# A change to a kernel

A Trainium2 kernel in Tile for eight cores. Each change is traced through the code before it is run; then its result is given, and at the end why.

## The inputs

From the reference program:

~~~python
kernel_name = 'mk_xattn_ffn_d1_seqx_r4_f427bd'
~~~

The reference program's inputs, by name, type and shape, before any split over the cores:

~~~text
x: bfloat16 [16, 128, 256]
ctx_1024: bfloat16 [16, 128, 256]
L0_xattn_wq: bfloat16 [256, 256]
L0_xattn_bq: bfloat16 [256]
L0_xattn_wk: bfloat16 [256, 256]
L0_xattn_bk: bfloat16 [256]
L0_xattn_wv: bfloat16 [256, 256]
L0_xattn_bv: bfloat16 [256]
L0_ffn_Wg: bfloat16 [256, 8]
L0_ffn_bg: bfloat16 [8]
L0_ffn_W1: bfloat16 [8, 256, 1024]
L0_ffn_b1: bfloat16 [8, 1024]
L0_ffn_W2: bfloat16 [8, 1024, 256]
L0_ffn_b2: bfloat16 [8, 256]
~~~

## The kernel

This version passes the check below.

~~~python
import contextlib
import concourse.bass as bass
import concourse.tile as tile
from concourse import mybir
from concourse.libnrt import (
    PhysicalAddress,
    get_dma_mask_from_physical,
    logical_to_physical_core_id,
)
F32 = mybir.dt.float32
BF16 = mybir.dt.bfloat16
I32 = mybir.dt.int32
U32 = mybir.dt.uint32
ALU = mybir.AluOpType
ACT = mybir.ActivationFunctionType
AX = mybir.AxisListType
ENG = mybir.EngineType
NE = 8
WIN = 256
def input_shard_spec():
    cores = ("core_a", "core_b", "hbm")
    return {"x": (cores, None, None), "ctx_1024": (cores, None, None)}
def kernel(tc, ins, outs):
    nc = tc.nc
    out = outs[0]
    x_d, ctx_d = ins["x"], ins["ctx_1024"]
    nosync = mybir.DependencyInfo(
        mybir.DependencyClass.NoSync, mybir.DependencyReason.DATA
    )
    def after(inst, dep):
        tc.add_manual_dep(inst.ins, dep.ins.name, nosync, reason="shape register")
    with contextlib.ExitStack() as st:
        cst = st.enter_context(tc.sbuf_pool(name="cst", bufs=1))
        wrk = st.enter_context(tc.sbuf_pool(name="wrk", bufs=1))
        st.enter_context(tc.manual_schedule(engines={ENG.PE, ENG.Activation, ENG.DVE}))
        def sb(shape, dt, name):
            return cst.tile(shape, dt, name=name)
        def tmp(shape, name, dt=F32):
            return wrk.tile(shape, dt, name=name)
        kpn = "(k p) n -> p k n"
        x_sb = sb([128, 2, 256], BF16, "x_sb")
        nc.sync.dma_start(x_sb[:], x_d[:, :, :].rearrange("b t d -> t b d"))
        c_sb = sb([128, 2, 256], BF16, "c_sb")
        nc.scalar.dma_start(c_sb[:], ctx_d[:, :, :].rearrange("b t d -> t b d"))
        wkn = sb([128, 2, 256], BF16, "wkn")
        nc.sync.dma_start(wkn[:], ins["L0_xattn_wk"][:, :].rearrange(kpn, p=128))
        wqn = sb([128, 2, 256], BF16, "wqn")
        nc.scalar.dma_start(wqn[:], ins["L0_xattn_wq"][:, :].rearrange(kpn, p=128))
        nc.scalar.preload_act_table(ACT.Exp)
        wv = sb([128, 2, 256], BF16, "wv")
        nc.sync.dma_start(wv[:], ins["L0_xattn_wv"][:, :].rearrange(kpn, p=128))
        bv_b = sb([128, 256], BF16, "bv_b")
        nc.sync.dma_start(bv_b[:], ins["L0_xattn_bv"][:].partition_broadcast(128))
        wg_bf = sb([128, 2, 8], BF16, "wg_bf")
        nc.scalar.dma_start(wg_bf[:], ins["L0_ffn_Wg"][:, :].rearrange(kpn, p=128))
        bg_b = sb([128, 8], BF16, "bg_b")
        nc.sync.dma_start(bg_b[:], ins["L0_ffn_bg"][:].partition_broadcast(128))
        b1n = sb([128, 128], BF16, "b1n")
        nc.scalar.dma_start(
            b1n[0:64, :], ins["L0_ffn_b1"][:, :].rearrange("e (a p) -> (e a) p", p=128)
        )
        w1 = [sb([128, 2, 1024], BF16, f"w1_{e}") for e in range(NE)]
        w2 = [sb([128, 8, 256], BF16, f"w2_{e}") for e in range(NE)]
        for e in range(NE):
            nc.sync.dma_start(w1[e][:], ins["L0_ffn_W1"][e, :, :].rearrange(kpn, p=128))
        for e in range(NE):
            nc.sync.dma_start(w2[e][:], ins["L0_ffn_W2"][e, :, :].rearrange(kpn, p=128))
        ident = sb([128, 128], BF16, "ident")
        nc.gpsimd.memset(ident[:], 0.0)
        nc.gpsimd.affine_select(
            out=ident[:], in_=ident[:], compare_op=ALU.not_equal, fill=1.0, base=0,
            pattern=[[-1, 128]], channel_multiplier=1,
        )
        bqrow = sb([128, 16, 32], BF16, "bqrow")
        nc.vector.memset(bqrow[:], 0.0)
        nc.gpsimd.dma_start(
            bqrow[0:1, :, 0:16], ins["L0_xattn_bq"][:].rearrange("(o h d) -> o h d", o=1, d=16)
        )
        wk = sb([128, 2, 16, 32], BF16, "wk")
        wq = sb([128, 2, 16, 32], BF16, "wq")
        nc.vector.memset(wk[:], 0.0)
        nc.vector.memset(wq[:], 0.0)
        ones = sb([128, 128], BF16, "ones")
        nc.vector.memset(ones[:], 1.0)
        negm = [sb([128, 4, 32], BF16, f"negm{b}") for b in range(2)]
        for b in range(2):
            nc.vector.memset(negm[b][:], 0.0)
        mhalf = sb([128, 2], F32, "mhalf")
        nc.gpsimd.memset(mhalf[:], -0.5)
        v_sb = sb([128, 2, 16, 17], BF16, "v_sb")
        nc.gpsimd.memset(v_sb[:, :, :, 16:17], 1.0)
        selm = sb([128, 4, 4], BF16, "selm")
        nc.gpsimd.memset(selm[:], 0.0)
        nc.gpsimd.affine_select(
            out=selm[:], in_=selm[:], compare_op=ALU.not_equal, fill=1.0, base=0,
            pattern=[[-32, 4], [-1, 4]], channel_multiplier=1,
        )
        x1 = sb([128, 2, 256], F32, "x1")
        cT = sb([128, 2, 256], BF16, "cT")
        xT = sb([128, 2, 256], BF16, "xT")
        kT = sb([128, 2, 4, 128], BF16, "kT")
        qT = sb([128, 2, 4, 128], BF16, "qT")
        xn = sb([128, 2, 256], BF16, "xn")
        mT = sb([128, 2, 128], BF16, "mT")
        pT = sb([128, 2, 4, 4, 128], BF16, "pT")
        x1T = sb([128, 2, 2, 128], F32, "x1T")
        x2 = sb([128, 2, 256], BF16, "x2")
        lg = sb([128, 2, 8], F32, "lg")
        mask = sb([128, 2, 8], BF16, "mask")
        mx = sb([128, 2, 8], F32, "mx")
        mi = sb([128, 2, 8], U32, "mi")
        wgc = sb([128, 2, 8], F32, "wgc")
        hv = "p k (h d) -> p k h d"
        def bs(b):
            return slice(b * 128, (b + 1) * 128)
        with tc.psum_pool(name="pa", bufs=1, reuse_waits="tile") as pa:
            nbuf = {"a": 4, "b": 2, "m": 2}
            def bank(tag, dt=F32):
                n = 512 if dt == F32 else 1024
                return pa.tile([128, n], dt, name="bank" + tag, tag=tag, bufs=nbuf[tag])
            def keep_busy(tile_, n):
                for _ in range(n):
                    nc.tensor.matmul(
                        tile_[:], lhsT=wk[:, 0, 0:4, :].rearrange("p h d -> p (h d)"),
                        rhs=wk[:, 0, :, :].rearrange("p h d -> p (h d)"), start=True, stop=True,
                    )
            keep_busy(bank("b"), 4)
            mva = sb([128, 2, 2], F32, "mva")
            rsa = sb([128, 2], F32, "rsa")
            s6 = [tmp([128, 6], f"as{b}") for b in range(2)]
            for b in range(2):
                nc.vector.bn_stats(s6[b][:], x_sb[:, b, :])
            vea = tmp([128, 2], "vea")
            for b in range(2):
                nc.vector.bn_aggr(mva[:, b, :], s6[b][:])
            nc.vector.tensor_scalar(vea[:], mva[:, :, 1], 1e-5, None, op0=ALU.add)
            nc.gpsimd.tensor_tensor(rsa[:], vea[:], mhalf[:], op=ALU.pow)
            nc.vector.tensor_copy(wk[:, :, :, 0:16], wkn[:].rearrange(hv, d=16))
            nc.vector.tensor_copy(wq[:, :, :, 0:16], wqn[:].rearrange(hv, d=16))
            identf = sb([128, 128], F32, "identf")
            nc.gpsimd.tensor_copy(identf[:], ident[:])
            xb = sb([128, 2, 256], F32, "xb")
            nc.gpsimd.tensor_tensor(
                xb[:], x_sb[:], bv_b[:, None, :].to_broadcast([128, 2, 256]), op=ALU.add
            )
            utri = sb([128, 128], BF16, "utri")
            nc.gpsimd.memset(utri[:], 0.0)
            nc.gpsimd.affine_select(
                out=utri[:], in_=utri[:], compare_op=ALU.is_gt, fill=1.0, base=0,
                pattern=[[-1, 128]], channel_multiplier=1,
            )
            iota = dict(allow_small_or_imprecise_dtypes=True)
            io8 = sb([128, 8], F32, "io8")
            nc.gpsimd.iota(io8[:], pattern=[[1, 8]], base=0, channel_multiplier=0, **iota)
            io1 = sb([128, 256], BF16, "io1")
            nc.gpsimd.iota(io1[:], pattern=[[1, 256]], base=1, channel_multiplier=0, **iota)
            pm = sb([128, 2, 8, 256], BF16, "pm")
            nc.gpsimd.memset(pm[:, 0, :, 128:256], 0.0)
            nc.gpsimd.memset(b1n[64:128, :], 0.0)
            ios = sb([128, 512], BF16, "ios")
            nc.gpsimd.iota(ios[:], pattern=[[1, 512]], base=-256, channel_multiplier=0, **iota)
            iot = sb([128, 2], F32, "iot")
            nc.gpsimd.iota(iot[:], pattern=[[128, 2]], base=1, channel_multiplier=1, **iota)
            cwb = sb([128, 2, 128], BF16, "cwb")
            nc.gpsimd.memset(cwb[:], 0.0)
            b2t = sb([128, 256], BF16, "b2t")
            nc.gpsimd.memset(b2t[:], 0.0)
            nc.gpsimd.dma_start(b2t[0:8, :], ins["L0_ffn_b2"][:, :])
            every = [sb([128, 7, 256], BF16, f"every{b}") for b in range(2)]
            tpc = bank("m", BF16)
            tpcv = tpc[:, 0:512].rearrange("p (k n) -> p k n", k=2)
            for b in range(2):
                for k in range(2):
                    nc.tensor.transpose(
                        tpcv[:, k, bs(b)], c_sb[:, b, k * 128:(k + 1) * 128], ident[:]
                    )
            nc.scalar.copy(cT[:], tpcv)
            def proj(w, g, k):
                return w[:, k, 4 * g:4 * g + 4, :].rearrange("p h d -> p (h d)")
            def keys(b, ps, groups):
                for g in groups:
                    for k in range(2):
                        nc.tensor.matmul(
                            ps[:, g * 128:(g + 1) * 128], lhsT=proj(wk, g, k), rhs=cT[:, k, bs(b)],
                            start=k == 0, stop=k == 1,
                        )
            def normed(b):
                nc.vector.tensor_scalar(
                    xn[:, b, :], x_sb[:, b, :], mva[:, b, 0:1], rsa[:, b:b + 1],
                    op0=ALU.subtract, op1=ALU.mult,
                )
            def flip(b):
                tp = bank("m", BF16)
                for k in range(2):
                    nc.tensor.transpose(
                        tp[:, k * 128:(k + 1) * 128], xn[:, b, k * 128:(k + 1) * 128], ident[:]
                    )
                nc.vector.tensor_copy(
                    xT[:, :, bs(b)], tp[:, 0:256].rearrange("p (k n) -> p k n", k=2)
                )
            def queries(b):
                ps = bank("b")
                for g in range(4):
                    o = ps[:, g * 128:(g + 1) * 128]
                    nc.tensor.matmul(
                        o, lhsT=bqrow[:, 4 * g:4 * g + 4, :].rearrange("p h d -> p (h d)"),
                        rhs=ones[:], start=True, stop=False,
                    )
                    for k in range(2):
                        nc.tensor.matmul(
                            o, lhsT=proj(wq, g, k), rhs=xT[:, k, bs(b)], start=False, stop=k == 1
                        )
                nc.scalar.mul(qT[:, b, :, :], ps[:].rearrange("p (g n) -> p g n", g=4), 0.25)
            def scores(b, tags):
                sbk = [bank(t) for t in tags]
                for g in range(4):
                    for j in range(4):
                        r = slice(32 * j, 32 * j + 16)
                        nc.tensor.matmul(
                            sbk[j][:, g * 128:(g + 1) * 128], lhsT=qT[r, b, g, :], rhs=kT[r, b, g, :],
                            start=True, stop=True,
                        )
                return sbk
            def maxes(b, sbk):
                for j in range(4):
                    nc.vector.tensor_reduce(
                        negm[b][:, j, 0:4], sbk[j][:].rearrange("p (g n) -> p g n", g=4),
                        axis=AX.X, op=ALU.max, negate=True,
                    )
            def flip_max(b, tag):
                tp = bank(tag, BF16)
                nc.tensor.transpose(
                    tp[:, 0:128], negm[b][:].rearrange("p a c -> p (a c)"), ident[:]
                )
                (nc.scalar.copy if b == 0 else nc.vector.tensor_copy)(mT[:, b, :], tp[:, 0:128])
            def shifted(b, tags):
                tbk = [bank(t) for t in tags]
                for g in range(4):
                    for j in range(4):
                        r = slice(32 * j, 32 * j + 16)
                        rr = slice(32 * j, 32 * j + 32)
                        o = tbk[j][:, g * 128:(g + 1) * 128]
                        nc.tensor.matmul(
                            o, lhsT=selm[rr, j, g:g + 1].to_broadcast([32, 128]), rhs=mT[rr, b, :],
                            start=True, stop=False,
                        )
                        nc.tensor.matmul(
                            o, lhsT=kT[r, b, g, :], rhs=qT[r, b, g, :], start=False, stop=True
                        )
                return tbk
            def exps(b, tbk):
                for j in range(4):
                    nc.scalar.activation(
                        pT[:, b, j, :, :], tbk[j][:].rearrange("p (g n) -> p g n", g=4), ACT.Exp
                    )
            def values(b, warm):
                po = bank("a")
                pov = po[:, 0:272].rearrange("p (h d) -> p h d", h=16)
                wb = bank("a")
                for j in range(4):
                    keep_busy(wb, warm)
                    for g in range(4):
                        nc.tensor.matmul(
                            pov[:, 4 * g + j, :], lhsT=pT[:, b, j, g, :],
                            rhs=v_sb[:, b, 4 * g + j, :], start=True, stop=True,
                        )
                return pov
            mvf = sb([128, 2, 2], F32, "mvf")
            rsf = sb([128, 2], F32, "rsf")
            def residual(b, pov):
                rd = tmp([128, 16], f"rd{b}")
                nc.vector.reciprocal(rd[:], pov[:, :, 16])
                at = tmp([128, 16, 16], f"at{b}")
                nc.vector.tensor_tensor(
                    at[:], pov[:, :, 0:16], rd[:, :, None].to_broadcast([128, 16, 16]), op=ALU.mult
                )
                nc.vector.tensor_tensor(
                    x1[:, b, :], at[:].rearrange("p h d -> p (h d)"), xb[:, b, :], op=ALU.add
                )
                f6 = tmp([128, 6], f"fs{b}")
                nc.vector.bn_stats(f6[:], x1[:, b, :])
                nc.vector.bn_aggr(mvf[:, b, :], f6[:])
                ve = tmp([128, 1], f"fve{b}")
                nc.vector.tensor_scalar(ve[:], mvf[:, b, 1:2], 1e-5, None, op0=ALU.add)
                nc.gpsimd.tensor_tensor(rsf[:, b:b + 1], ve[:], mhalf[:, 0:1], op=ALU.pow)
            def gate_flip(b):
                xp = bank("a")
                for k in range(2):
                    nc.tensor.transpose(
                        xp[:, k * 128:(k + 1) * 128], x1[:, b, k * 128:(k + 1) * 128], identf[:]
                    )
                (nc.vector.tensor_copy if b == 0 else nc.scalar.copy)(
                    x1T[:, b, :, :], xp[:, 0:256].rearrange("p (k n) -> p k n", k=2)
                )
            def gate_mm(b):
                gp_ = bank("a")
                for k in range(2):
                    nc.tensor.matmul(
                        gp_[:, 0:8], lhsT=x1T[:, b, k, :], rhs=wgc[:, k, :],
                        start=k == 0, stop=k == 1,
                    )
                return gp_
            def top2(b, gp_):
                nc.vector.scalar_tensor_tensor(
                    lg[:, b, :], in0=gp_[:, 0:8], scalar=rsf[:, b:b + 1], in1=bg_b[:],
                    op0=ALU.mult, op1=ALU.add,
                )
                nc.vector.max(mx[:, b, :], lg[:, b, :])
                nc.vector.max_index(mi[:, b, :], mx[:, b, :], lg[:, b, :])
                oh = tmp([128, 8], f"oh{b}")
                nc.vector.tensor_scalar(oh[:], io8[:], mi[:, b, 0:1], None, op0=ALU.is_equal)
                nc.vector.scalar_tensor_tensor(
                    mask[:, b, :], in0=io8[:], scalar=mi[:, b, 1:2], in1=oh[:],
                    op0=ALU.is_equal, op1=ALU.add,
                )
            def norm2(b):
                nc.vector.tensor_scalar(
                    x2[:, b, :], x1[:, b, :], mvf[:, b, 0:1], rsf[:, b:b + 1],
                    op0=ALU.subtract, op1=ALU.mult,
                )
            ps = bank("b")
            keys(0, ps, range(4))
            nc.scalar.copy(kT[:, 0, :, :], ps[:].rearrange("p (g n) -> p g n", g=4))
            normed(0)
            normed(1)
            flip(0)
            queries(0)
            ps = bank("b")
            keys(1, ps, range(4))
            nc.scalar.copy(kT[:, 1, :, :], ps[:].rearrange("p (g n) -> p g n", g=4))
            s0 = scores(0, "aaaa")
            flip(1)
            queries(1)
            ps = bank("m")
            for b in range(2):
                for k in range(2):
                    nc.tensor.matmul(
                        ps[:, b * 256:(b + 1) * 256], lhsT=cT[:, k, bs(b)],
                        rhs=wv[:, k, :], start=k == 0, stop=k == 1,
                    )
            nc.scalar.copy(
                v_sb[:, :, :, 0:16], ps[:].rearrange("p (b h d) -> p b h d", b=2, h=16)
            )
            wgm = bank("m")
            for k in range(2):
                nc.tensor.matmul(
                    wgm[:, 0:8], lhsT=ones[:], rhs=wg_bf[:, k, :], start=k == 0, stop=k == 1
                )
            for k in range(2):
                nc.vector.scalar_tensor_tensor(
                    wgc[:, k, :], in0=wgm[:, 0:8], scalar=-1.0 / 256, in1=wg_bf[:, k, :],
                    op0=ALU.mult, op1=ALU.add,
                )
            s1 = scores(1, "bbmm")
            maxes(0, s0)
            flip_max(0, "a")
            t0 = shifted(0, "aaaa")
            exps(0, t0)
            maxes(1, s1)
            flip_max(1, "b")
            t1 = shifted(1, "bbmm")
            v0 = values(0, 1)
            exps(1, t1)
            residual(0, v0)
            gate_flip(0)
            nc.scalar.preload_act_table(ACT.Gelu_apprx_tanh)
            v1 = values(1, 1)
            residual(1, v1)
            g0 = gate_mm(0)
            top2(0, g0)
            norm2(0)
            keep_busy(bank("b"), 2)
            gate_flip(1)
            keep_busy(bank("b"), 2)
            g1 = gate_mm(1)
            top2(1, g1)
            norm2(1)
            rkp = bank("a")
            nc.tensor.matmul(rkp[:, 0:8], lhsT=utri[:], rhs=mask[:, 0, :], start=True, stop=True)
            nc.tensor.matmul(rkp[:, 16:24], lhsT=ones[:], rhs=mask[:, 0, :], start=True, stop=False)
            nc.tensor.matmul(rkp[:, 16:24], lhsT=ones[:], rhs=mask[:, 1, :], start=False, stop=True)
            nc.tensor.matmul(rkp[:, 8:16], lhsT=ones[:], rhs=mask[:, 0, :], start=True, stop=False)
            nc.tensor.matmul(rkp[:, 8:16], lhsT=utri[:], rhs=mask[:, 1, :], start=False, stop=True)
            ci = sb([1, 16], I32, "ci")
            nc.vector.tensor_scalar(ci[0:1, 0:8], rkp[0:1, 16:24], 1.0, None, op0=ALU.max)
            rk = sb([128, 2, 8], F32, "rk")
            nc.vector.tensor_tensor(
                rk[:], rkp[:, 0:16].rearrange("p (b e) -> p b e", b=2), mask[:], op=ALU.mult
            )
            cnt = sb([128, 8], F32, "cnt")
            nc.vector.tensor_copy(cnt[:], rkp[:, 16:24])
        off = sb([128, 8], F32, "off")
        def windows(e):
            nc.vector.tensor_scalar(
                pm[:, 0, e, 0:128], io1[:, 0:128], rk[:, 0, e:e + 1], None, op0=ALU.is_equal
            )
            nc.vector.tensor_scalar(
                pm[:, 1, e, :], io1[:], rk[:, 1, e:e + 1], None, op0=ALU.is_equal
            )
        def loads(ap, eng, lo, hi):
            _, vals = nc.values_load_multi_w_load_instructions(
                ap, engines=[eng], min_val=lo, max_val=hi,
                skip_runtime_bounds_check_because="token counts of 256 tokens",
            )
            return vals
        with tc.collective(
            replica_groups=[list(range(8))], shared_outs=[every[0][:], every[1][:]], sems=2
        ) as cc, tc.psum_pool(name="pf", bufs=1, reuse_waits="tile") as pf:
            h = [sb([128, 8, WIN], BF16, f"h{e}") for e in range(NE)]
            xe = [sb([128, 2, WIN], BF16, f"xe{e}") for e in range(NE)]
            ys = [sb([128, 512 + WIN], BF16, f"ys{i}") for i in range(2)]
            yps = [pf.tile([128, 2, WIN], F32, name=f"yps{i}", tag=f"yp{i}", bufs=1) for i in range(2)]
            for i in range(2):
                nc.tensor.matmul(
                    yps[i][:].rearrange("p a n -> p (a n)"), lhsT=ident[:],
                    rhs=wk[:, 0, :, :].rearrange("p h d -> p (h d)"), start=True, stop=True,
                )
            pe_sh = [nc.tensor.shape_register(e) for e in range(NE)]
            pe_bc = [nc.tensor.shape_register(8 + e) for e in range(NE)]
            ac_x = [nc.scalar.shape_register(e) for e in range(NE)]
            ac_h = [nc.scalar.shape_register(8 + e) for e in range(NE)]
            mv_pe, mv_x = [], []
            cnt_pe = loads(ci[0:1, 0:8], ENG.PE, 1, 256)
            cnt_act = loads(ci[0:1, 0:8], ENG.Activation, 1, 256)
            def set_shapes(e):
                m = nc.tensor.move_shape(
                    [pe_sh[e], pe_bc[e], pe_sh[e + 1], pe_bc[e + 1]],
                    [[(1, cnt_pe[e])], [(0, cnt_pe[e])], [(1, cnt_pe[e + 1])], [(0, cnt_pe[e + 1])]],
                )
                mv_pe.extend([m, m])
                m = nc.scalar.move_shape(
                    [ac_x[e], ac_h[e], ac_x[e + 1], ac_h[e + 1]],
                    [
                        [(1, cnt_act[e]), (WIN, 2)], [(1, cnt_act[e]), (WIN, 4)],
                        [(1, cnt_act[e + 1]), (WIN, 2)], [(1, cnt_act[e + 1]), (WIN, 4)],
                    ],
                )
                mv_x.extend([m, m])
            def gather(e):
                xg = pf.tile([128, 2, WIN], F32, name="xg", tag="one", bufs=2)
                for dk in range(2):
                    for b in range(2):
                        m = nc.tensor.matmul(
                            xg[:, dk, :].shape_from_register(pe_sh[e]),
                            lhsT=x2[:, b, dk * 128:(dk + 1) * 128],
                            rhs=pm[:, b, e, :].shape_from_register(pe_sh[e]),
                            start=b == 0, stop=b == 1,
                        )
                        after(m, mv_pe[e])
                a = nc.scalar.activation(
                    xe[e][:].shape_from_register(ac_x[e]), xg[:].shape_from_register(ac_x[e]), ACT.Copy
                )
                after(a, mv_x[e])
            def layer1(e):
                for hf in range(2):
                    hp = pf.tile([128, 4, WIN], F32, name="hp", tag="two", bufs=2)
                    for i in range(4):
                        fb = 4 * hf + i
                        row = e * 8 + fb
                        m = nc.tensor.matmul(
                            hp[:, i, :].shape_from_register(pe_sh[e]), lhsT=b1n[:],
                            rhs=ident[:, row:row + 1].to_broadcast([128, WIN]).shape_from_register(
                                pe_bc[e]
                            ),
                            start=True, stop=False,
                        )
                        after(m, mv_pe[e])
                        for k in range(2):
                            m = nc.tensor.matmul(
                                hp[:, i, :].shape_from_register(pe_sh[e]),
                                lhsT=w1[e][:, k, fb * 128:(fb + 1) * 128],
                                rhs=xe[e][:, k, :].shape_from_register(pe_sh[e]),
                                start=False, stop=k == 1,
                            )
                            after(m, mv_pe[e])
                    a = nc.scalar.activation(
                        h[e][:, 4 * hf:4 * hf + 4, :].shape_from_register(ac_h[e]),
                        hp[:].shape_from_register(ac_h[e]), ACT.Gelu_apprx_tanh,
                    )
                    after(a, mv_x[e])
            def layer2(e):
                yp = yps[e % 2]
                for db in range(2):
                    for fb in range(8):
                        m = nc.tensor.matmul(
                            yp[:, db, :].shape_from_register(pe_sh[e]),
                            lhsT=w2[e][:, fb, db * 128:(db + 1) * 128],
                            rhs=h[e][:, fb, :].shape_from_register(pe_sh[e]),
                            start=fb == 0, stop=fb == 7,
                        )
                        after(m, mv_pe[e])
                nc.vector.tensor_copy(ys[0][:, bass.ds(off_dve[e], WIN)], yp[:, 0, :])
                nc.scalar.copy(ys[1][:, bass.ds(off_act[e], WIN)], yp[:, 1, :])
            set_shapes(0)
            windows(0)
            gather(0)
            windows(1)
            set_shapes(2)
            gather(1)
            windows(2)
            layer1(0)
            cum = tmp([128, 8], "cum")
            nc.vector.tensor_tensor_scan(
                cum[:], ones[:, 0:8], cnt[:], 0.0, op0=ALU.mult, op1=ALU.add
            )
            nc.vector.tensor_tensor(off[:], cum[:], cnt[:], op=ALU.subtract)
            nc.vector.tensor_copy(ci[0:1, 8:16], off[0:1, :])
            set_shapes(4)
            gather(2)
            off_act = loads(ci[0:1, 8:16], ENG.Activation, 0, 512)
            for e in range(3, NE):
                windows(e)
            off_dve = loads(ci[0:1, 8:16], ENG.DVE, 0, 512)
            layer1(1)
            set_shapes(6)
            gather(3)
            layer2(0)
            cw = sb([128, 2, 8], F32, "cw")
            ex = tmp([128, 2, 8], "ex")
            nc.vector.tensor_tensor(
                ex[:], lg[:], mx[:, :, 0:1].to_broadcast([128, 2, 8]), op=ALU.subtract
            )
            th = tmp([128, 2, 8], "th")
            nc.scalar.activation(th[:], ex[:], ACT.Tanh, scale=0.5)
            ps_ = tmp([128, 2, 8], "posm")
            nc.vector.tensor_tensor(
                ps_[:], rk[:], off[:, None, :].to_broadcast([128, 2, 8]), op=ALU.add
            )
            nc.vector.tensor_tensor(ps_[:], ps_[:], mask[:], op=ALU.mult)
            ph = tmp([128, 2], "ph")
            nc.vector.tensor_reduce(ph[:], ps_[:], axis=AX.X, op=ALU.max)
            pt = tmp([128, 2], "pt")
            nc.vector.tensor_reduce(pt[:], ps_[:], axis=AX.X, op=ALU.add)
            pc = tmp([128, 2, 2], "pc")
            nc.vector.tensor_scalar(pc[:, :, 0], ph[:], -257.0, None, op0=ALU.add)
            nc.vector.scalar_tensor_tensor(
                pc[:, :, 1], in0=pt[:], scalar=-257.0, in1=ph[:], op0=ALU.add, op1=ALU.subtract
            )
            phl = sb([128, 2, 2, 512], BF16, "phl")
            for b in range(2):
                for i in range(2):
                    nc.vector.tensor_scalar(
                        phl[:, b, i, :], ios[:], pc[:, b, i:i + 1], None, op0=ALU.is_equal
                    )
            layer1(2)
            gather(4)
            layer2(1)
            dx = tmp([128, 2, 8], "dx")
            nc.vector.tensor_scalar(dx[:], th[:], -1.0, 1.0, op0=ALU.mult, op1=ALU.add)
            nc.vector.reciprocal(dx[:], dx[:])
            nc.vector.scalar_tensor_tensor(
                ex[:], in0=th[:], scalar=1.0, in1=dx[:], op0=ALU.add, op1=ALU.mult
            )
            zs = tmp([128, 2], "zs")
            nc.vector.tensor_reduce(zs[:], ex[:], axis=AX.X, op=ALU.add)
            em = tmp([128, 2, 8], "em")
            nc.vector.tensor_tensor(em[:], ex[:], mask[:], op=ALU.mult)
            es = tmp([128, 2], "es")
            nc.vector.tensor_reduce(es[:], em[:], axis=AX.X, op=ALU.add)
            nc.vector.scalar_tensor_tensor(
                es[:], in0=zs[:], scalar=1e-8, in1=es[:], op0=ALU.mult, op1=ALU.add
            )
            rdn = tmp([128, 2], "rdn")
            nc.vector.reciprocal(rdn[:], es[:])
            nc.vector.tensor_tensor(
                cw[:], em[:], rdn[:, :, None].to_broadcast([128, 2, 8]), op=ALU.mult
            )
            tci = sb([128, 2, 2, 2], BF16, "tci")
            ch = tmp([128, 2, 8], "ch")
            nc.vector.tensor_tensor(
                ch[:], ps_[:], ph[:, :, None].to_broadcast([128, 2, 8]), op=ALU.is_equal
            )
            nc.vector.tensor_tensor(ch[:], ch[:], cw[:], op=ALU.mult)
            chs = tmp([128, 2], "chs")
            nc.vector.tensor_reduce(chs[:], ch[:], axis=AX.X, op=ALU.add)
            cts = tmp([128, 2], "cts")
            nc.vector.tensor_reduce(cts[:], cw[:], axis=AX.X, op=ALU.add)
            nc.vector.tensor_copy(tci[:, :, 0, 0], iot[:])
            nc.vector.tensor_copy(tci[:, :, 1, 0], iot[:])
            nc.vector.tensor_copy(tci[:, :, 0, 1], chs[:])
            nc.vector.tensor_tensor(tci[:, :, 1, 1], cts[:], chs[:], op=ALU.subtract)
            nc.vector.tensor_copy(cwb[:, :, 0:8], cw[:])
            layer1(3)
            gather(5)
            layer2(2)
            layer1(4)
            gather(6)
            layer2(3)
            layer1(5)
            gather(7)
            layer2(4)
            tcp = pf.tile([128, 4, 2], F32, name="tcp", tag="one", bufs=2)
            for s in range(4):
                n = 0
                for b in range(2):
                    for i in range(2):
                        nc.tensor.matmul(
                            tcp[:, s, :], lhsT=phl[:, b, i, s * 128:(s + 1) * 128],
                            rhs=tci[:, b, i, :], start=n == 0, stop=n == 3,
                        )
                        n += 1
            tcs = sb([128, 4, 2], F32, "tcs")
            nc.vector.tensor_copy(tcs[:], tcp[:])
            sm = sb([128, 4, 256], BF16, "sm")
            for s in range(4):
                nc.vector.tensor_scalar(
                    sm[:, s, :], io1[:], tcs[:, s, 0:1], tcs[:, s, 1:2],
                    op0=ALU.is_equal, op1=ALU.mult,
                )
            layer1(6)
            layer2(5)
            cTp = pf.tile([128, 2, 128], BF16, name="cTp", tag="one", bufs=2)
            for b in range(2):
                nc.tensor.transpose(cTp[:, b, :], cwb[:, b, :], ident[:])
            cwT = sb([128, 2, 128], BF16, "cwT")
            nc.vector.tensor_copy(cwT[:], cTp[:])
            layer1(7)
            layer2(6)
            layer2(7)
            acc = []
            for b in range(2):
                a_ = pf.tile([128, 256], F32, name="acc", tag="two", bufs=2)
                nc.tensor.matmul(a_[:], lhsT=cwT[:, b, :], rhs=b2t[:], start=True, stop=False)
                acc.append(a_)
            ysl = sb([128, 4, 256], BF16, "ysl")
            for db in range(2):
                tp = pf.tile([128, 4, 128], BF16, name="tp", tag="one", bufs=2)
                for s in range(4):
                    nc.tensor.transpose(tp[:, s, :], ys[db][:, s * 128:(s + 1) * 128], ident[:])
                (nc.vector.tensor_copy if db == 0 else nc.scalar.copy)(
                    ysl[:, :, db * 128:(db + 1) * 128], tp[:]
                )
            o_sb = [sb([128, 256], BF16, f"o_sb{b}") for b in range(2)]
            ov = out[:, :, :].rearrange("(r b) t d -> b t r d", b=2)
            for b in range(2):
                for s in range(4):
                    nc.tensor.matmul(
                        acc[b][:], lhsT=sm[:, s, b * 128:(b + 1) * 128],
                        rhs=ysl[:, s, :], start=False, stop=s == 3,
                    )
                nc.vector.tensor_tensor(o_sb[b][:], acc[b][:], x1[:, b, :], op=ALU.add)
            for arm in tc.SwitchCoreId([ENG.Pool, ENG.SP]):
                rank = arm.logical % 8
                root = logical_to_physical_core_id(
                    arm.logical - rank, arm.node_id_4, trn_type="TRN2"
                )
                me = arm.pa.phys
                if rank == 0:
                    inc = 0
                    for r in range(1, 8):
                        p = logical_to_physical_core_id(
                            arm.logical + r, arm.node_id_4, trn_type="TRN2"
                        )
                        inc += bin(get_dma_mask_from_physical(p, root)).count("1")
                    cc.wait_entry_barrier(synchronizes=[every[0][:], every[1][:]])
                    for b in range(2):
                        nc.sync.dma_start(ov[b, :, 0, :], o_sb[b][:])
                    for b in range(2):
                        cc.wait_inc(cc.sems[b], inc, acquire=[every[b][:]])
                        nc.sync.dma_start(ov[b, :, 1:8, :], every[b][:])
                else:
                    pa_ = PhysicalAddress.from_phys(root, node_id=arm.node_id_4)
                    for b in range(2):
                        cc.remote_dma(
                            every[b][:, rank - 1, :], o_sb[b][:], remote_sem=cc.sems[b],
                            pid=pa_.pnc, routing_id=pa_.rid,
                            dma_engine_mask=get_dma_mask_from_physical(me, root),
                        )
~~~

## The check

Each version is built for the chip and then run in the instruction-level simulator with its race detector on. The run must end, and the outputs must be finite and agree with the reference within bounds. A version can fail by a data race, a semaphore race, a deadlock, NaN or inf, wrong values, a read of memory that it has not written, or a refusal by the build. The simulator fills memory that was never written with NaN and refuses most reads of bytes that still belong to an earlier tile. Tile gives a tile its slot at its first write; tiles of one tag take their slots in the order in which the code first writes them, while other ready work may be reordered; a deadlock over slots is found when the kernel is built.

## Change 1, to the kernel above

~~~diff
--- before.py
+++ after.py
@@ -76,6 +76,10 @@
         nc.gpsimd.dma_start(
             bqrow[0:1, :, 0:16], ins["L0_xattn_bq"][:].rearrange("(o h d) -> o h d", o=1, d=16)
         )
+        warm_w = sb([128, 512], BF16, "warm_w")
+        nc.vector.memset(warm_w[:], 0.5)
+        mhalf = sb([128, 2], F32, "mhalf")
+        nc.gpsimd.memset(mhalf[:], -0.5)
         wk = sb([128, 2, 16, 32], BF16, "wk")
         wq = sb([128, 2, 16, 32], BF16, "wq")
         nc.vector.memset(wk[:], 0.0)
@@ -85,8 +89,6 @@
         negm = [sb([128, 4, 32], BF16, f"negm{b}") for b in range(2)]
         for b in range(2):
             nc.vector.memset(negm[b][:], 0.0)
-        mhalf = sb([128, 2], F32, "mhalf")
-        nc.gpsimd.memset(mhalf[:], -0.5)
         v_sb = sb([128, 2, 16, 17], BF16, "v_sb")
         nc.gpsimd.memset(v_sb[:, :, :, 16:17], 1.0)
         selm = sb([128, 4, 4], BF16, "selm")
@@ -118,21 +120,21 @@
             def bank(tag, dt=F32):
                 n = 512 if dt == F32 else 1024
                 return pa.tile([128, n], dt, name="bank" + tag, tag=tag, bufs=nbuf[tag])
-            def keep_busy(tile_, n):
+            def keep_busy(tile_, n, heads=16):
                 for _ in range(n):
                     nc.tensor.matmul(
-                        tile_[:], lhsT=wk[:, 0, 0:4, :].rearrange("p h d -> p (h d)"),
-                        rhs=wk[:, 0, :, :].rearrange("p h d -> p (h d)"), start=True, stop=True,
-                    )
-            keep_busy(bank("b"), 4)
+                        tile_[:, 0:heads * 32], lhsT=warm_w[:, 0:128], rhs=warm_w[:, 0:heads * 32],
+                        start=True, stop=True,
+                    )
+            keep_busy(bank("b"), 5)
             mva = sb([128, 2, 2], F32, "mva")
             rsa = sb([128, 2], F32, "rsa")
             s6 = [tmp([128, 6], f"as{b}") for b in range(2)]
             for b in range(2):
                 nc.vector.bn_stats(s6[b][:], x_sb[:, b, :])
-            vea = tmp([128, 2], "vea")
             for b in range(2):
                 nc.vector.bn_aggr(mva[:, b, :], s6[b][:])
+            vea = tmp([128, 2], "vea")
             nc.vector.tensor_scalar(vea[:], mva[:, :, 1], 1e-5, None, op0=ALU.add)
             nc.gpsimd.tensor_tensor(rsa[:], vea[:], mhalf[:], op=ALU.pow)
             nc.vector.tensor_copy(wk[:, :, :, 0:16], wkn[:].rearrange(hv, d=16))
@@ -253,12 +255,9 @@
                     nc.scalar.activation(
                         pT[:, b, j, :, :], tbk[j][:].rearrange("p (g n) -> p g n", g=4), ACT.Exp
                     )
-            def values(b, warm):
-                po = bank("a")
+            def values(b, po, js):
                 pov = po[:, 0:272].rearrange("p (h d) -> p h d", h=16)
-                wb = bank("a")
-                for j in range(4):
-                    keep_busy(wb, warm)
+                for j in js:
                     for g in range(4):
                         nc.tensor.matmul(
                             pov[:, 4 * g + j, :], lhsT=pT[:, b, j, g, :],
@@ -324,12 +323,12 @@
             normed(0)
             normed(1)
             flip(0)
+            flip(1)
             queries(0)
             ps = bank("b")
             keys(1, ps, range(4))
             nc.scalar.copy(kT[:, 1, :, :], ps[:].rearrange("p (g n) -> p g n", g=4))
             s0 = scores(0, "aaaa")
-            flip(1)
             queries(1)
             ps = bank("m")
             for b in range(2):
@@ -341,6 +340,7 @@
             nc.scalar.copy(
                 v_sb[:, :, :, 0:16], ps[:].rearrange("p (b h d) -> p b h d", b=2, h=16)
             )
+            maxes(0, s0)
             wgm = bank("m")
             for k in range(2):
                 nc.tensor.matmul(
@@ -352,27 +352,39 @@
                     op0=ALU.mult, op1=ALU.add,
                 )
             s1 = scores(1, "bbmm")
-            maxes(0, s0)
             flip_max(0, "a")
             t0 = shifted(0, "aaaa")
             exps(0, t0)
             maxes(1, s1)
+            po0, wb = bank("a"), bank("a")
+            v0 = values(0, po0, [0])
+            keep_busy(wb, 1)
+            values(0, po0, [1])
+            keep_busy(wb, 1)
+            values(0, po0, [2])
             flip_max(1, "b")
             t1 = shifted(1, "bbmm")
-            v0 = values(0, 1)
+            values(0, po0, [3])
             exps(1, t1)
             residual(0, v0)
             gate_flip(0)
             nc.scalar.preload_act_table(ACT.Gelu_apprx_tanh)
-            v1 = values(1, 1)
+            po1 = bank("a")
+            v1 = values(1, po1, [0, 1])
+            wb = bank("b")
+            keep_busy(wb, 1)
+            values(1, po1, [2])
+            keep_busy(wb, 1)
+            values(1, po1, [3])
             residual(1, v1)
             g0 = gate_mm(0)
             top2(0, g0)
             norm2(0)
-            keep_busy(bank("b"), 2)
+            keep_busy(wb, 2)
             gate_flip(1)
-            keep_busy(bank("b"), 2)
+            keep_busy(wb, 2, 8)
             g1 = gate_mm(1)
+            keep_busy(wb, 3)
             top2(1, g1)
             norm2(1)
             rkp = bank("a")
@@ -391,6 +403,14 @@
             nc.vector.tensor_copy(cnt[:], rkp[:, 16:24])
         off = sb([128, 8], F32, "off")
         def windows(e):
+            if e >= 6:
+                for b in range(2):
+                    n = 128 * (b + 1)
+                    nc.gpsimd.tensor_tensor(
+                        pm[:, b, e, 0:n], io1[:, 0:n], rk[:, b, e:e + 1].to_broadcast([128, n]),
+                        op=ALU.is_equal,
+                    )
+                return
             nc.vector.tensor_scalar(
                 pm[:, 0, e, 0:128], io1[:, 0:128], rk[:, 0, e:e + 1], None, op0=ALU.is_equal
             )
@@ -413,7 +433,7 @@
             for i in range(2):
                 nc.tensor.matmul(
                     yps[i][:].rearrange("p a n -> p (a n)"), lhsT=ident[:],
-                    rhs=wk[:, 0, :, :].rearrange("p h d -> p (h d)"), start=True, stop=True,
+                    rhs=warm_w[:], start=True, stop=True,
                 )
             pe_sh = [nc.tensor.shape_register(e) for e in range(NE)]
             pe_bc = [nc.tensor.shape_register(8 + e) for e in range(NE)]
@@ -479,18 +499,18 @@
                     )
                     after(a, mv_x[e])
             def layer2(e):
-                yp = yps[e % 2]
                 for db in range(2):
                     for fb in range(8):
                         m = nc.tensor.matmul(
-                            yp[:, db, :].shape_from_register(pe_sh[e]),
+                            yps[db][:, e % 2, :].shape_from_register(pe_sh[e]),
                             lhsT=w2[e][:, fb, db * 128:(db + 1) * 128],
                             rhs=h[e][:, fb, :].shape_from_register(pe_sh[e]),
                             start=fb == 0, stop=fb == 7,
                         )
                         after(m, mv_pe[e])
-                nc.vector.tensor_copy(ys[0][:, bass.ds(off_dve[e], WIN)], yp[:, 0, :])
-                nc.scalar.copy(ys[1][:, bass.ds(off_act[e], WIN)], yp[:, 1, :])
+                nc.vector.tensor_copy(ys[0][:, bass.ds(off_dve[e], WIN)], yps[0][:, e % 2, :])
+            def layer2_out(e):
+                nc.scalar.copy(ys[1][:, bass.ds(off_act[e], WIN)], yps[1][:, e % 2, :])
             set_shapes(0)
             windows(0)
             gather(0)
@@ -539,10 +559,12 @@
             phl = sb([128, 2, 2, 512], BF16, "phl")
             for b in range(2):
                 for i in range(2):
-                    nc.vector.tensor_scalar(
-                        phl[:, b, i, :], ios[:], pc[:, b, i:i + 1], None, op0=ALU.is_equal
+                    nc.gpsimd.tensor_tensor(
+                        phl[:, b, i, :], ios[:], pc[:, b, i:i + 1].to_broadcast([128, 512]),
+                        op=ALU.is_equal,
                     )
             layer1(2)
+            layer2_out(0)
             gather(4)
             layer2(1)
             dx = tmp([128, 2, 8], "dx")
@@ -581,12 +603,15 @@
             nc.vector.tensor_tensor(tci[:, :, 1, 1], cts[:], chs[:], op=ALU.subtract)
             nc.vector.tensor_copy(cwb[:, :, 0:8], cw[:])
             layer1(3)
+            layer2_out(1)
             gather(5)
             layer2(2)
             layer1(4)
+            layer2_out(2)
             gather(6)
             layer2(3)
             layer1(5)
+            layer2_out(3)
             gather(7)
             layer2(4)
             tcp = pf.tile([128, 4, 2], F32, name="tcp", tag="one", bufs=2)
@@ -608,6 +633,7 @@
                     op0=ALU.is_equal, op1=ALU.mult,
                 )
             layer1(6)
+            layer2_out(4)
             layer2(5)
             cTp = pf.tile([128, 2, 128], BF16, name="cTp", tag="one", bufs=2)
             for b in range(2):
@@ -615,8 +641,11 @@
             cwT = sb([128, 2, 128], BF16, "cwT")
             nc.vector.tensor_copy(cwT[:], cTp[:])
             layer1(7)
+            layer2_out(5)
             layer2(6)
+            layer2_out(6)
             layer2(7)
+            layer2_out(7)
             acc = []
             for b in range(2):
                 a_ = pf.tile([128, 256], F32, name="acc", tag="two", bufs=2)
@@ -632,12 +661,15 @@
                 )
             o_sb = [sb([128, 256], BF16, f"o_sb{b}") for b in range(2)]
             ov = out[:, :, :].rearrange("(r b) t d -> b t r d", b=2)
+            for db in range(2):
+                ds_ = slice(db * 128, (db + 1) * 128)
+                for b in range(2):
+                    for s in range(4):
+                        nc.tensor.matmul(
+                            acc[b][:, ds_], lhsT=sm[:, s, b * 128:(b + 1) * 128],
+                            rhs=ysl[:, s, ds_], start=False, stop=db == 1 and s == 3,
+                        )
             for b in range(2):
-                for s in range(4):
-                    nc.tensor.matmul(
-                        acc[b][:], lhsT=sm[:, s, b * 128:(b + 1) * 128],
-                        rhs=ysl[:, s, :], start=False, stop=s == 3,
-                    )
                 nc.vector.tensor_tensor(o_sb[b][:], acc[b][:], x1[:, b, :], op=ALU.add)
             for arm in tc.SwitchCoreId([ENG.Pool, ENG.SP]):
                 rank = arm.logical % 8
~~~

### Trace

1. Hunks in order.
 - `warm_w` [128,512] BF16 is added with a DVE memset of 0.5; the `mhalf` memset moves up.
 - `keep_busy` reads `warm_w` instead of `wk` and gains `heads`; five warm matmuls; `vea` is declared later.
 - `values` takes a tile `po` and a list `js`; the filler matmuls move to the caller.
 - `flip(1)` moves before `queries(0)`; `maxes(0, s0)` moves before `wgm`; the attention tail is re-interleaved (tags a, b, m).
 - `windows(6)` and `windows(7)` go to Pool; `phl` goes to Pool.
 - The `yps` init reads `warm_w`; `layer2` writes `yps[db][:, e % 2]`; the ACT copy becomes `layer2_out`.
 - The `acc` loop becomes db-outer, with stop only at `db == 1 and s == 3`.

2. `warm_w`: the memset precedes the first `keep_busy(bank("b"), 5)` in code and covers all 512 columns. lhsT is [128,128], rhs is [128,512] or [128,256] for heads=8, and the output is `tile_[:, 0:512]` or `0:256`, at most one 2 KiB bank. Each result is 128·0.25 = 32, finite. The extra SBUF is 1 KiB per partition; the large tiles (w1, w2, h at 32 KiB each, pm, pT, every, xe) leave the sum well below 208 KiB.

3. `mhalf` is still written before the `pow` that reads it. `vea` is still written by the `tensor_scalar` that follows both `bn_aggr` calls.

4. Tag m (2 slots) in first-write order: tpc, flip0, flip1, v projection, wgm, s1[2], s1[3], t1[2], t1[3]. flip1 needs tpc released by `nc.scalar.copy(cT[:], tpcv)`, which is earlier on ACT. The v projection needs flip0's DVE copy. wgm needs flip1's DVE copy. Does moving `maxes(0, s0)` ahead of the wgc instructions make a cycle? s1[3] needs wgm read by DVE, behind maxes(0), which needs only s0, earlier on PE. No cycle.

5. Tag b (2 slots): warm, keys0, queries0, keys1, queries1, s1[0], s1[1], flip_max1, t1[0], t1[1], the late wb. flip_max1 needs s1[0] released by maxes(1); t1[0] needs s1[1], same source; t1[1] needs flip_max1's copy on DVE, which stands right after maxes(1). The late wb needs t1[0] released by exp j=0 of batch 1; PE has already waited for j=0 and j=1 in `values(1, po1, [0, 1])`.

6. Tag a (4 slots): s0 ×4, flip_max0, t0 ×4, po0, wb, xp0, po1, gate0, xp1, gate1, rkp. po0 takes the slot released by exp 0 of batch 0, wb by exp 1; xp0, po1, gate0, xp1, gate1 and rkp then take whichever slots are free of those released by exp 2 and exp 3, by the first wb, whose last writer is a PE matmul, by po0, read by `residual(0, v0)`, by xp0, copied on DVE, and by po1, read in residual(1). Each release is issued by something earlier on its engine. `po0, wb = bank("a"), bank("a")` takes slots only at first write, po0 first, as the code writes them.

7. Question: could the three in-order queues block each other in the new interleave? PE runs values0[0..2], transpose of negm1, shifted(1), values0[3]. The transpose wants maxes(1) on DVE, which wants s1, earlier on PE. shifted(1) wants `mT[:, 1]` from DVE, ahead of residual(0) there. residual(0) wants values0[3], which waits on exp j=3 of batch 0, ahead of exps(1) on ACT. Then gate_flip(0) on PE waits on residual(0), and its copy precedes residual(1) on DVE. No loop.

8. Are all 16 heads of `pov` written before `residual` reads? `v0` views po0; js 0, 1, 2, 3 are all issued before residual(0), and [0,1], 2, 3 before residual(1). Every matmul is start and stop, so cleared written-bits harm nothing: by the Trainium skill's PSUM page, the start flag clears bits and leaves data.

9. Pool `windows`: b=0 has n=128, b=1 has n=256; columns 128:256 of block 0 come from the `pm[:, 0, :, 128:256]` memset. Operands are `io1[:, 0:n]`, `rk[:, b, e:e+1].to_broadcast([128, n])` and the pm slice, all SBUF, so Pool's lack of PSUM access is not touched. BF16 integers to 256 are exact, and rk is a whole number or 0. Mixed-dtype comparison on Pool is not printed elsewhere in the kernel before the change; the Trainium skill says its ordinary elementwise path computes in fp32, and Pool already takes broadcast operands in the `xb` add.

10. `phl` on Pool: ios spans -256..255, exact in BF16; pc is position minus 257, so positions 1..512 map onto it. pc is written before, and the tcp matmuls come after layer2(4). All SBUF, same values as before.

11. `yps` trips. e=0: db0 into yps[0] half 0, db1 into yps[1] half 0. DVE copies yps[0] at once; ACT copies yps[1] in `layer2_out(0)`. e=1 writes half 1 of the same banks. Does PE then collide with a reader in the same bank at another address? Code order is layer2(0), layer1(2), out(0), gather(4), layer2(1); middle trip layer2(4), layer1(6), out(4), layer2(5); last layer2(6), out(6), layer2(7), out(7). Each reader precedes the next writer, both on one tile, and dependencies within a tensor are kept per bank across engines, so PE waits. ACT's out(0) sits behind layer1(2)'s gelus, whose matmuls PE issues before layer2(1): no cycle.

12. start at fb=0 of e=1 clears the bits of half 0 too, but e=0's group is finished. The init matmul fills both halves, so the 256-wide copies read finite stale columns past the count; `ys` receives them at off+count, where the next expert overwrites on the same engine in expert order. The last expert ends at 512, and only columns 0..511 are transposed. `layer2_out(7)` precedes those transposes.

13. `acc`: the start matmul covers all 256 columns and sets their bits; db0 and db1 then add to their halves with start=False, s = 0..3 for each b. The two tiles sit in different "two" slots. Columns 0:128 never see a stop flag; the skill states that last_mm has no observable effect. The add to x1 follows all eight matmuls. `ysl[:, s, ds_]` is written by the matching copy.

14. Weighing: no fault found. The riskiest new access is PE writing one half of `yps[1]` beside ACT's deferred read of the other; `layer2_out(e)` standing before `layer2(e+1)` on one tile closes it. Residual doubt lies in Pool's `is_equal` with mixed dtypes and the half-covered stop flag. The forecast is a pass.

Verdict before the run: it passes the check (chance of passing: 84 in 100).

### Result

The version was refused by the build.

~~~text
AssertionError: tensor_tensor on nc.gpsimd: is_equal with in0 dt.bfloat16, in1 dt.float32 and out dt.bfloat16 has no Pool-engine datapath: with a floating-point out the Pool engine runs only pow, or add, subtract and mult on floating-point inputs (neuron-cc: NCC_IBIR766 "the Pool engine only supports pow/add/subtract/mult for float TensorTensor", or NCC_IXCG966 / NCC_IXCG083 when in0 is a 32- or 64-bit integer); use nc.vector.tensor_tensor
~~~

## Trying a fix

The message refuses a `tensor_tensor` on `nc.gpsimd` with `is_equal`, in0 bfloat16, in1 float32 and out bfloat16: for a floating-point out Pool runs only pow, or add, subtract and mult on floating-point inputs. The `if e >= 6` branch of `windows` matches exactly: `io1` and `pm` are BF16 and `rk` is F32. It is reached for experts 6 and 7. The `phl` loop has the same slip, with BF16 `ios` and `phl` and F32 `pc`, so curing only `windows` would leave a second refusal. Both branches came with change 1. The repair can supply the comparison on `nc.vector`. The `nc.vector.tensor_scalar` form already builds the other windows from the same operands; rewriting equality in Pool arithmetic would add intermediates and rounding questions.

~~~diff
--- before.py
+++ after.py
@@ -404,12 +404,4 @@
         off = sb([128, 8], F32, "off")
         def windows(e):
-            if e >= 6:
-                for b in range(2):
-                    n = 128 * (b + 1)
-                    nc.gpsimd.tensor_tensor(
-                        pm[:, b, e, 0:n], io1[:, 0:n], rk[:, b, e:e + 1].to_broadcast([128, n]),
-                        op=ALU.is_equal,
-                    )
-                return
             nc.vector.tensor_scalar(
                 pm[:, 0, e, 0:128], io1[:, 0:128], rk[:, 0, e:e + 1], None, op0=ALU.is_equal
@@ -560,7 +552,6 @@
             for b in range(2):
                 for i in range(2):
-                    nc.gpsimd.tensor_tensor(
-                        phl[:, b, i, :], ios[:], pc[:, b, i:i + 1].to_broadcast([128, 512]),
-                        op=ALU.is_equal,
+                    nc.vector.tensor_scalar(
+                        phl[:, b, i, :], ios[:], pc[:, b, i:i + 1], None, op0=ALU.is_equal
                     )
             layer1(2)
~~~

No Pool comparison through `tensor_tensor` remains, and both replacements are forms that the passing kernel built. On DVE they stand behind the `yps[0]` copy of `layer2(0)`, whose matmuls PE issues earlier, so no queue cycle arises, and no buffer is added. The remaining risk is a fault that the refusal hid: the re-interleaved bank slots, the deferred `layer2_out` copies, or the stop flag covering half of `acc`. The slot orders recount cleanly, so a pass is likely. Chance of passing: 86 in 100.

The patched version passed the check.

The run confirms that `nc.vector.tensor_scalar` at both sites builds and passes; it tested the two hunks only together, and nothing ran on a chip. The patch cures the fault and gives up both moves to Pool, so DVE carries these masks again. The forecast's "On DVE they stand behind the `yps[0]` copy of `layer2(0)`" holds for `phl` alone: `for e in range(3, NE)` issues `windows(6)` and `windows(7)` before `layer2(0)`.

## Why change 1 failed

The deciding rule comes from the message: a Pool `tensor_tensor` with a floating-point output has no comparison, whatever the memory space or the mix of input dtypes. Before the change these masks were built by `tensor_scalar` on `nc.vector`, with the position as a per-partition scalar, so the rule never applied to them. The build stops at its first refusal; that this was `windows(6)` rather than the `phl` loop is likely from code order.

On a chip. The build refuses this version, so no program exists and nothing reaches a chip.

The trace in hindsight. Step 9 reached the guilty lines and went wrong. It noted that a "Mixed-dtype comparison on Pool is not printed elsewhere", then closed on fp32 arithmetic and on the `xb` add. Arithmetic precision and a broadcast add say nothing of whether `is_equal` exists on Pool. Step 10 passed `phl` with "All SBUF, same values as before", without checking the operation, so it missed the second site.

The printed code gave a hint. Every Pool `tensor_tensor` in the first kernel is `add` or `pow`, and its comparisons through `tensor_scalar`, `scalar_tensor_tensor` and `tensor_tensor` are on `nc.vector`; Pool's `not_equal` and `is_gt` occur only as `compare_op` of `affine_select`, another instruction. That pattern is a warning, while the rule itself must be known.

Step 14 named Pool's `is_equal`, but only for its "mixed dtypes" and beside the stop flag, and its "no fault found" and forecast of a pass were wrong. The slot orders in steps 4 to 6 recount correctly, and the patched version, which keeps the new interleave and the split stop flag in `acc`, showed no second fault.

To carry over. When a change moves work from the Vector engine to a Pool `tensor_tensor` with a floating-point output, check the ALU op itself: the builder accepts only pow, or add, subtract and mult on floating-point inputs, so that instruction cannot build an `is_equal` mask with such an output on Pool; the forms on `nc.vector` can. A legal memory space or a Pool add nearby does not show that a comparison is supported.
